# A change to a kernel

A Trainium2 kernel in raw Bass. Each change is traced through the code before it is run; then its result is given, and at the end why.

## The inputs

The reference program's inputs, by name, type and shape:

~~~text
L0_attn_inp: float32 [8, 512, 128]
L0_attn_W_logA: float32 [16, 1, 8]
L0_attn_b_logA: float32 [16, 1]
L0_attn_W_XBC: float32 [16, 136, 8]
L0_attn_b_XBC: float32 [16, 136]
L0_attn_W_gate: float32 [16, 8, 8]
L0_attn_b_gate: float32 [16, 8]
L0_attn_W_out: float32 [128, 128]
L0_attn_b_out: float32 [128]
L0_ffn_wqkv: float32 [2, 128, 1536]
L0_ffn_q_scale: float32 [2, 64]
L0_ffn_k_scale: float32 [2, 64]
L0_ffn_wo: float32 [2, 512, 128]
L0_ffn_ln_g: float32 [2, 128]
L0_ffn_ln_b: float32 [2, 128]
L0_ffn_w1: float32 [2, 128, 682]
L0_ffn_b1: float32 [2, 682]
L0_ffn_w2: float32 [2, 341, 128]
L0_ffn_b2: float32 [2, 128]
~~~

## The kernel

This version passes the check below. Parts that the changes do not touch are left out, as marked.

~~~python
from contextlib import ExitStack
import concourse.bass as bass
from concourse import mybir
F32 = mybir.dt.float32
BF16 = mybir.dt.bfloat16
ALU = mybir.AluOpType
ACT = mybir.ActivationFunctionType
AX = mybir.AxisListType
NB, T, D = 8, 512, 128
P = 128
NT = T // P
MH, CH, NS = 16, D // 16, 64
PAIRS = MH // 2
HQ = 4
XW = 160
PARTS = 80
EPS = 1e-5
HEADS, DH, WIN, DEPTH = 8, 64, 64, 2
HID = D * 4 * 2 // 3
F_QKV, F_O, F_1 = 0, 1536, 2048
F_2 = F_1 + 2 * HID
F_N = F_2 + 3 * P
FADE_N = (NT - 2) * D
OUT_AT, TURN_AT, TURN1_AT, LOG_A_AT = 1, 5, 8, 10
C_ID, C_CAUSAL, C_MASK, C_MASK0, C_CENTRE, C_NAT, C_OWN, C_HEADS = 0, 128, 256, 384, 512, 640, 768, 1024
C_SCAN = C_HEADS + 2 * MH
C_TAB = C_SCAN + T
C_SEL = C_TAB + 4 * NT * 64
C_NSEL = C_SEL + MH * P
C_N = C_NSEL + MH * P
W_B, W_C, W_X, W_G, W_O, W_LA, W_BB, W_BC, W_BG, W_BLA = 0, 1024, 2048, 2176, 2304, 2432, 2448, 2456, 2464, 2465
W_N = 2466
def mixer_phase(nc, x, wm, rows, consts, X1, XT):
    with ExitStack() as ctx:
        def sb(name, shape, dt=F32):
            return ctx.enter_context(nc.sbuf_tensor(name, shape, dt))
        def sem(name):
            return ctx.enter_context(nc.semaphore(name))
        cst = sb("m_const", [P, C_TAB])
        w = sb("m_w", [P, W_N])
        bias_x = sb("m_bias_x", [P, D])
        bias_o = sb("m_bias_o", [P, D])
        ident_b = sb("m_ident_b", [P, P], BF16)
# ... lines 44 to 51 left out
        centred = [sb(f"m_centred{n}", [P, NT, D]) for n in range(2)]
        csq = [sb(f"m_csq{n}", [P, NT, D]) for n in range(2)]
        square_sums = [sb(f"m_square_sums{n}", [P, NT]) for n in range(2)]
        var_eps = [sb(f"m_var_eps{n}", [P, NT]) for n in range(2)]
        rstd = [sb(f"m_rstd{n}", [P, NT]) for n in range(2)]
        xn = [sb(f"m_xn{n}", [P, NT, D]) for n in range(2)]
        xnT = sb("m_xnT", [P, T])
        log_a = sb("m_log_a", [MH, T])
        cum = sb("m_cum", [MH, T])
        rest1 = sb("m_rest1", [MH, T])
        rest2 = sb("m_rest2", [MH, T])
        part2 = sb("m_part2", [MH, T], BF16)
        cum_parts = sb("m_cum_parts", [P, T], BF16)
# ... lines 65 to 67 left out
        BT = sb("m_BT", [P, PAIRS, T])
        sel_f = BT[:, :, :].rearrange("p a t -> p (a t)")
        CT = sb("m_CT", [P, PAIRS, T])
        decay = sb("m_decay", [P, 4, T])
        AG = sb("m_AG", [P, 4, T])
        B_tok = sb("m_B_tok", [P, NT - 1, PAIRS * P])
        from_start = sb("m_from_start", [P, T])
# ... lines 75 to 77 left out
        gate = sb("m_gate", [P, T])
        y_gated = sb("m_y_gated", [P, T])
        y_inter = sb("m_y_inter", [P, T - P])
        x_plus = sb("m_x_plus", [P, T])
        psP = [ctx.enter_context(nc.psum_tensor(f"m_ring{i}", [P, 512], F32)) for i in range(2)]
        psD = [ctx.enter_context(nc.psum_tensor(f"m_diff{i}", [P, 512], F32)) for i in range(2)]
        psG = [ctx.enter_context(nc.psum_tensor(f"m_G{i}", [P, 512], F32)) for i in range(2)]
        psY = ctx.enter_context(nc.psum_tensor("m_Y", [P, 512], F32))
        psI = ctx.enter_context(nc.psum_tensor("m_I", [P, 512], F32))
# ... lines 87 to 92 left out
        def counted(name, n):
            return name, sem("m_" + name), n
        s_const, s_setup, s_x = sem("m_s_const"), sem("m_s_setup"), sem("m_s_x")
        norm_names = ("mean", "centred", "csq", "ve", "rstd", "xn")
        norm_done = [{k: counted(f"{k}{n}_done", 2 if k in ("mean", "ve") else 1) for k in norm_names} for n in range(2)]
        xT_full, xnT_done = counted("xT_full", 1), counted("xnT_done", 1)
        la_full, la_done, cum_done = counted("la_full", 1), counted("la_done", 1), counted("cum_done", 1)
        part_done = counted("part_done", 4)
        rest_done = counted("rest_done", 2)
        xb_done, xs_done = counted("xb_done", 1), counted("xs_done", 1)
        bc_done, gate_done = counted("bc_done", 2 * PAIRS), counted("gate_done", 1)
        start_done, fade_done = counted("start_done", 1), counted("fade_done", 1)
        diff_full, decay_done = counted("diff_full", MH), counted("decay_done", MH)
        g_full, ag_done, y_full = counted("g_full", MH), counted("ag_done", MH), counted("y_full", MH)
        bt_done, xf_done, delta_done = counted("bt_done", 6), counted("xf_done", 1), counted("delta_done", 3)
        state_done, i_full, mix_done = counted("state_done", 4), counted("i_full", 1), counted("mix_done", 4)
        plus_done, o_full, x1_done = counted("plus_done", 1), counted("o_full", 1), counted("x1_done", 1)
        x1T_full, xT2_done = counted("x1T_full", 1), counted("xT2_done", 1)
        def has(eng, c, s, k=None):
            _, semaphore, n = c
            assert k is None or k > -n
            eng.wait_ge(semaphore, (s + 1) * n + (n if k is None else k))
        read_by = {"X": (xb_done, 1), "gate": (gate_done, 1), "start": (start_done, 1), "fade": (fade_done, 1)}
        read_by |= {k + str(p): (bc_done, 2 * p + i + 1) for p in range(PAIRS) for i, k in enumerate("BC")}
# ... lines 117 to 121 left out
        def ring_wait_free(eng, name, s):
            b, u = ring_use(name)
            before, k = read_by[ring[b::2][u - 1]]
            has(eng, before, s, k if u else k - before[2])
            return psP[b]
        def ring_wait_full(eng, name, s):
            b, u = ring_use(name)
            eng.wait_ge(ring_full[b], (s + 1) * uses[b] + u + 1)
            return psP[b]
        def filled(mm, name):
            mm.then_inc(ring_full[ring_use(name)[0]], 1)
        producers = {
            "pe": [xT_full, la_full, diff_full, g_full, y_full, i_full, o_full, x1T_full],
            "act": [norm_done[0]["csq"], norm_done[1]["csq"], xnT_done, la_done, part_done, xs_done, bc_done, gate_done,
                    start_done, fade_done, decay_done, bt_done, xT2_done],
            "dve": [norm_done[n][k] for n in range(2) for k in ("mean", "centred", "ve", "xn")]
                   + [cum_done, rest_done, xb_done, ag_done, xf_done, delta_done, state_done, mix_done, x1_done],
            "pool": [norm_done[0]["rstd"], norm_done[1]["rstd"], plus_done],
        }
        def credit(eng, who):
            for _, semaphore, n in producers[who]:
                eng.sem_inc(semaphore, n)
        def over_sequences(eng, first, body, last):
            first()
            body(0, False, True)
            with eng.Fori(1, NB - 1) as s:
                body(s, True, True)
            body(NB - 1, True, False)
            last()
        block = ctx.enter_context(nc.Block())
        @block.sync
        def _(sp):
            sp.dma_start(cst[:, :], consts[:, 0:C_TAB]).then_inc(s_const, 16)
            sp.dma_start(w[:, :], wm).then_inc(s_const, 16)
            sp.dma_start(sel_f, consts[:, C_SEL:C_N]).then_inc(s_const, 16)
            sp.dma_start(bias_x[:, :], rows[0:1, :].broadcast_to([P, D])).then_inc(s_const, 16)
            sp.dma_start(bias_o[:, :], rows[1:2, :].broadcast_to([P, D])).then_inc(s_const, 16)
            for s in range(NB):
                if s:
                    sp.wait_ge(s_x, 16 * s)
                sp.dma_start(X1[:, s * NT:(s + 1) * NT, :],
                             x[s].rearrange("(t p) d -> p t d", p=P)).then_inc(s_x, 16)
        @block.tensor
        def _(pe):
            credit(pe, "pe")
            for b in range(2):
                pe.sem_inc(ring_full[b], uses[b])
            pe.wait_ge(s_setup, 9)
            def turn_norm(n, s):
                has(pe, norm_done[n]["xn"], s)
                for t in range(NT):
                    mm = pe.transpose(psI[:, t * P:(t + 1) * P], xn[n][:, t, :], ident)
                mm.then_inc((xT_full, x1T_full)[n][1], 1)
            def turn_first(s):
                has(pe, xT2_done, s - 1, 0)
                has(pe, la_done, s - 1)
                turn_norm(0, s)
            def log_a_of(s):
                has(pe, xnT_done, s)
                pe.matmul(psI[0:MH, :], w[:, W_LA:W_LA + MH], xnT[:, :], start=True, stop=True).then_inc(la_full[1], 1)
            def project_out(s):
                has(pe, mix_done, s)
                for t in range(NT):
                    mm = pe.matmul(psI[:, t * P:(t + 1) * P], y_gated[:, t * P:(t + 1) * P], w[:, W_O:W_O + D],
                                   start=True, stop=True)
                mm.then_inc(o_full[1], 1)
            def turn_second(s):
                has(pe, x1_done, s)
                turn_norm(1, s)
            def intra(h, s):
                g, j = h // HQ, h % HQ
                has(pe, ag_done, s, h + 1)
                if h == 0:
                    has(pe, xs_done, s)
                    has(pe, mix_done, s, 0)
                for c in range(NT):
                    mm = pe.matmul(psY[32 * g:32 * g + 32, c * P:(c + 1) * P],
                                   x_spread[:, c * HQ + g, 32 * j:32 * j + 32], AG[:, h % 4, c * P:(c + 1) * P],
                                   start=(j == 0 and c == 0), stop=(j == HQ - 1), skip_group_check=True)
                mm.then_inc(y_full[1], 1)
            def states(i, s, after):
                if i < 6:
# ... lines 204 to 218 left out
                elif i >= 12 and i < 15:
# ... lines 220 to 233 left out
                    if c == NT - 2:
                        mm.then_inc(i_full[1], 1)
            def first():
                turn_first(0)
                log_a_of(0)
            def body(s, before, after):
                has(pe, xnT_done, s)
                bank = ring_wait_free(pe, "X", s)
                for t in range(NT):
                    mm = pe.matmul(bank[:, t * P:(t + 1) * P], xnT[:, t * P:(t + 1) * P], w[:, W_X:W_X + D],
                                   start=True, stop=True)
                filled(mm, "X")
                for p in range(PAIRS):
                    for k, off in (("B", W_B), ("C", W_C)):
                        bank = ring_wait_free(pe, f"{k}{p}", s)
                        filled(pe.matmul(bank[:, :], w[:, off + p * P:off + (p + 1) * P], xnT[:, :], start=True,
                                         stop=True), f"{k}{p}")
                    if before and p == OUT_AT:
                        project_out(s - 1)
                    if before and p == TURN_AT:
                        turn_second(s - 1)
                bank = ring_wait_free(pe, "gate", s)
                filled(pe.matmul(bank[:, :], w[:, W_G:W_G + D], xnT[:, :], start=True, stop=True), "gate")
                has(pe, part_done, s)
                bank = ring_wait_free(pe, "start", s)
                filled(pe.matmul(bank[:, :], nat_b[0:PARTS, :], cum_parts[0:PARTS, :], start=True, stop=True), "start")
# ... lines 260 to 269 left out
                for h in range(MH):
# ... lines 271 to 283 left out
                    for c in range(NT):
                        cols = slice(c * P, (c + 1) * P)
                        mm = pe.matmul(psD[h % 2][:, cols], cum_parts[0:PARTS, cols], nsel_b[0:PARTS, h, :],
                                       start=False, stop=(c == NT - 1), skip_group_check=True)
                    mm.then_inc(diff_full[1], 1)
                    if after and h == TURN1_AT:
                        turn_first(s + 1)
                    if after and h == LOG_A_AT:
                        log_a_of(s + 1)
                    states(h, s, after)
                    if h:
                        intra(h - 1, s)
                intra(MH - 1, s)
            def last():
                project_out(NB - 1)
                turn_second(NB - 1)
            over_sequences(pe, first, body, last)
        @block.scalar
        def _(act):
            credit(act, "act")
            act.wait_ge(s_const, 80)
            act.activation(ident_b[:, :], cst[:, C_ID:C_ID + P], ACT.Copy).then_inc(s_setup, 1)
            act.activation(nat_b[:, :], cst[:, C_NAT:C_NAT + P], ACT.Copy).then_inc(s_setup, 1)
            act.activation(causal_b[:, :, :], cst[:, C_CAUSAL:C_CAUSAL + P].unsqueeze(1).broadcast_to([P, NT, P]),
                           ACT.Copy).then_inc(s_setup, 1)
            act.activation(heads_b[:, :], cst[:, C_HEADS:C_HEADS + 2 * MH], ACT.Copy).then_inc(s_setup, 1)
            act.activation(sel_b[:, :, :].rearrange("p h i -> p (h i)"), sel_f[:, 0:MH * P], ACT.Copy).then_inc(s_setup, 1)
            act.activation(nsel_b[:, :, :].rearrange("p h i -> p (h i)"), sel_f[:, MH * P:], ACT.Copy).then_inc(s_setup, 1)
            act.wait_ge(s_setup, 9)
            def squares(n, s):
                done = norm_done[n]
                has(act, done["centred"], s)
                has(act, done["ve"], s, -1)
                act.activation(csq[n][:, :, :], centred[n][:, :, :], ACT.Square).then_inc(done["csq"][1], 1)
            def xnT_of(s):
                has(act, xT_full, s)
                act.activation(xnT[:, :], psI[:, :], ACT.Copy).then_inc(xnT_done[1], 1)
            def log_a_of(s):
                has(act, la_full, s)
                has(act, cum_done, s, 0)
                act.activation(log_a[:, :], psI[0:MH, :], ACT.Identity,
                               bias=w[0:MH, W_BLA:W_BLA + 1]).then_inc(la_done[1], 1)
            def second_norm(s):
                has(act, x1T_full, s)
                act.activation(XT[:, bass.ds(s * T, T)], psI[:, :], ACT.Copy).then_inc(xT2_done[1], 1)
            def first():
                squares(0, 0)
                xnT_of(0)
                log_a_of(0)
            def body(s, before, after):
                has(act, cum_done, s)
                has(act, diff_full, s, 0)
                act.activation(cum_parts[0:MH, :], cum[:, :], ACT.Copy).then_inc(part_done[1], 1)
                has(act, xb_done, s)
                has(act, y_full, s, 0)
                has(act, xf_done, s, 0)
                act.activation(x_spread[:, :, :].rearrange("p a (h x) -> p a h x", x=40)[:, :, :, 0:CH],
                               x_biased[:, :].rearrange("p (a h x) -> p a h x", h=HQ, x=CH),
                               ACT.Silu).then_inc(xs_done[1], 1)
                has(act, g_full, s, 0)
                has(act, i_full, s, 0)
                for p in range(PAIRS):
                    for k, off, to in (("B", W_BB, BT), ("C", W_BC, CT)):
                        bank = ring_wait_full(act, f"{k}{p}", s)
                        act.activation(to[:, p, :], bank[:, :], ACT.Silu,
                                       bias=w[:, off + p:off + p + 1]).then_inc(bc_done[1], 1)
                    if p == 1:
                        has(act, rest_done, s, 1)
                        act.activation(part2[:, :], rest1[:, :], ACT.Copy).then_inc(part_done[1], 1)
                        act.activation(cum_parts[32:32 + MH, :], rest1[:, :], ACT.Copy).then_inc(part_done[1], 1)
                    if p == 2 and before:
                        squares(1, s - 1)
                    if p == 4:
                        has(act, rest_done, s, 2)
                        act.activation(cum_parts[64:64 + MH, :], rest2[:, :], ACT.Copy).then_inc(part_done[1], 1)
                    if p == TURN_AT and before:
                        second_norm(s - 1)
                bank = ring_wait_full(act, "gate", s)
                has(act, mix_done, s, 0)
                act.activation(gate[:, :], bank[:, :], ACT.Identity, bias=w[:, W_BG:W_BG + 1]).then_inc(gate_done[1], 1)
                bank = ring_wait_full(act, "start", s)
                act.activation(from_start[:, :], bank[:, :], ACT.Exp).then_inc(start_done[1], 1)
                bank = ring_wait_full(act, "fade", s)
                has(act, state_done, s, 0)
                act.activation(fades[:, :], bank[:, 0:FADE_N + (NT - 1) * MH], ACT.Exp).then_inc(fade_done[1], 1)
                for h in range(MH):
                    has(act, diff_full, s, h + 1)
                    has(act, ag_done, s, h - 3)
                    act.activation(decay[:, h % 4, :], psD[h % 2][:, :], ACT.Exp).then_inc(decay_done[1], 1)
                    if h < 6:
                        bank = ring_wait_full(act, f"Bt{h}", s)
                        has(act, delta_done, s, 0)
                        act.activation(B_tok[:, h // 2, (h % 2) * 512:(h % 2) * 512 + 512], bank[:, :],
                                       ACT.Copy).then_inc(bt_done[1], 1)
                    if after and h == 4:
                        squares(0, s + 1)
                    if after and h == TURN1_AT:
                        xnT_of(s + 1)
                    if after and h == LOG_A_AT:
                        log_a_of(s + 1)
            def last():
                squares(1, NB - 1)
                second_norm(NB - 1)
            over_sequences(act, first, body, last)
        @block.gpsimd
        def _(pool):
            credit(pool, "pool")
            pool.memset(half_neg[:, :], -0.5).then_inc(s_setup, 1)
            pool.memset(cum_parts[:, :], 0.0).then_inc(s_setup, 1)
            pool.memset(x_spread[:, :, :], 0.0).then_inc(s_setup, 1)
            pool.wait_ge(s_setup, 9)
            def inverse_root(n, s):
                has(pool, norm_done[n]["ve"], s)
                pool.tensor_tensor(rstd[n][:, :], var_eps[n][:, :], half_neg[:, :],
                                   ALU.pow).then_inc(norm_done[n]["rstd"][1], 1)
            def body(s, before, after):
                if before:
                    inverse_root(1, s - 1)
                pool.wait_ge(s_x, (s + 1) * 16)
                has(pool, x1_done, s, 0)
                pool.tensor_tensor(x_plus[:, :].rearrange("p (t d) -> p t d", d=D), X1[:, bass.ds(s * NT, NT), :],
                                   bias_o[:, :].unsqueeze(1).broadcast_to([P, NT, D]), ALU.add).then_inc(plus_done[1], 1)
                if after:
                    inverse_root(0, s + 1)
            over_sequences(pool, lambda: inverse_root(0, 0), body, lambda: inverse_root(1, NB - 1))
        @block.vector
        def _(dve):
            credit(dve, "dve")
            dve.wait_ge(s_const, 80)
            dve.wait_ge(s_setup, 9)
            def norm(n, s, step):
                done = norm_done[n]
                tiles = X1[:, bass.ds(s * NT, NT), :]
                def spread(v):
                    return v.unsqueeze(2).broadcast_to([P, NT, D])
                if step == 0:
                    dve.nop(nofuse=True)
                    dve.tensor_reduce(sums[n][:, :], tiles, AX.X, ALU.add).then_inc(done["mean"][1], 1)
                    has(dve, done["mean"], s, 1)
                    dve.tensor_scalar(mean[n][:, :], sums[n][:, :], 1 / D, None, ALU.mult).then_inc(done["mean"][1], 1)
                elif step == 1:
                    has(dve, done["mean"], s)
                    has(dve, done["csq"], s, 0)
                    has(dve, done["xn"], s, 0)
                    dve.tensor_tensor(centred[n][:, :, :], tiles, spread(mean[n][:, :]),
                                      ALU.subtract).then_inc(done["centred"][1], 1)
                elif step == 2:
                    has(dve, done["csq"], s)
                    dve.tensor_reduce(square_sums[n][:, :], csq[n][:, :, :], AX.X, ALU.add).then_inc(done["ve"][1], 1)
                    has(dve, done["ve"], s, 1)
                    dve.tensor_scalar(var_eps[n][:, :], square_sums[n][:, :], 1 / D, EPS, ALU.mult,
                                      ALU.add).then_inc(done["ve"][1], 1)
                else:
                    has(dve, (xnT_done, xT2_done)[n], s, 0)
                    has(dve, done["rstd"], s)
                    dve.tensor_tensor(xn[n][:, :, :], centred[n][:, :, :], spread(rstd[n][:, :]),
                                      ALU.mult).then_inc(done["xn"][1], 1)
            def cumulate(s):
                has(dve, part_done, s, 0)
                has(dve, rest_done, s, 0)
                has(dve, la_done, s)
                dve.tensor_tensor_scan(cum[:, :], cst[0:MH, C_SCAN:C_SCAN + T], log_a[:, :], 0.0, ALU.mult,
                                       ALU.add).then_inc(cum_done[1], 1)
            def combine(s):
                has(dve, i_full, s)
                has(dve, start_done, s)
                dve.tensor_tensor(y_inter[:, :], psI[:, 0:T - P], from_start[:, P:], ALU.mult).then_inc(mix_done[1], 1)
                has(dve, gate_done, s)
                has(dve, mix_done, s, 1)
                dve.tensor_tensor(y_inter[:, :], y_inter[:, :], gate[:, P:], ALU.mult).then_inc(mix_done[1], 1)
                has(dve, y_full, s)
                dve.tensor_tensor(y_gated[:, :], psY[:, :], gate[:, :], ALU.mult).then_inc(mix_done[1], 1)
                has(dve, mix_done, s, 3)
                dve.tensor_tensor(y_gated[:, P:], y_gated[:, P:], y_inter[:, :], ALU.add).then_inc(mix_done[1], 1)
            def add_output(s):
                has(dve, plus_done, s)
                has(dve, o_full, s)
                dve.tensor_tensor(X1[:, bass.ds(s * NT, NT), :], psI[:, :].rearrange("p (t d) -> p t d", d=D),
                                  x_plus[:, :].rearrange("p (t d) -> p t d", d=D), ALU.add).then_inc(x1_done[1], 1)
                has(dve, x1_done, s)
                for step in range(4):
                    norm(1, s, step)
            def states(i, s):
                if i == 0:
                    has(dve, fade_done, s)
                    has(dve, xs_done, s)
                    spread = x_spread[:, 0:(NT - 1) * HQ, :].rearrange("p a (h x) -> p (a h) x", x=40)
                    dve.tensor_tensor(x_fade[:, :, :].rearrange("p c (h x) -> p (c h) x", x=CH), spread[:, :, 0:CH],
                                      fades[:, FADE_N:].unsqueeze(2).broadcast_to([P, (NT - 1) * MH, CH]),
                                      ALU.mult).then_inc(xf_done[1], 1)
                elif 7 <= i < 10:
                    c = i - 7
                    bank = ring_wait_full(dve, f"dS{c}", s)
                    to = state[:, 0, :, :] if c == 0 else delta[:, c, :, :]
                    dve.tensor_tensor(to, bank[:, 0:PAIRS * 32].rearrange("p (a b) -> p a b", b=32), own,
                                      ALU.mult).then_inc(delta_done[1], 1)
                elif i in (10, 11):
                    c = i - 9
# ... lines 482 to 486 left out
                    dve.tensor_tensor(halves(state[:, c, :, :]), halves(state[:, c - 1, :, :]),
                                      fades[:, (c - 1) * D:c * D].rearrange("p (g x) -> p g x", x=32).unsqueeze(2)
                                      .broadcast_to([P, HQ, 2, 32]), ALU.mult).then_inc(state_done[1], 1)
                    has(dve, state_done, s, 2 * c - 1)
                    dve.tensor_tensor(state[:, c, :, :], state[:, c, :, :], delta[:, c, :, :],
                                      ALU.add).then_inc(state_done[1], 1)
            def first():
                dve.wait_ge(s_x, 16)
                for step in range(4):
                    norm(0, 0, step)
                cumulate(0)
            def body(s, before, after):
                if before:
                    combine(s - 1)
                bank = ring_wait_full(dve, "X", s)
                has(dve, xs_done, s, 0)
                dve.tensor_tensor(x_biased[:, :].rearrange("p (t d) -> p t d", d=D), bank[:, :].rearrange("p (t d) -> p t d", d=D),
                                  bias_x[:, :].unsqueeze(1).broadcast_to([P, NT, D]), ALU.add).then_inc(xb_done[1], 1)
                has(dve, part_done, s, 1)
                has(dve, rest_done, s, 0)
                dve.tensor_tensor(rest1[:, :], cum[:, :], cum_parts[0:MH, :], ALU.subtract).then_inc(rest_done[1], 1)
                if before:
                    add_output(s - 1)
                has(dve, part_done, s, 3)
                has(dve, rest_done, s, 1)
                dve.tensor_tensor(rest2[:, :], rest1[:, :], part2[:, :], ALU.subtract).then_inc(rest_done[1], 1)
                for h in range(MH):
                    has(dve, g_full, s, h + 1)
                    has(dve, decay_done, s, h + 1)
                    has(dve, y_full, s, h - 3)
                    dve.tensor_tensor(AG[:, h % 4, :], psG[h % 2][:, :], decay[:, h % 4, :], ALU.mult).then_inc(ag_done[1], 1)
                    states(h, s)
                    if after:
                        if h == 1:
                            dve.wait_ge(s_x, (s + 2) * 16)
                        if h in (1, 2, 4, 6):
                            norm(0, s + 1, (1, 2, 4, 6).index(h))
                        if h == LOG_A_AT + 1:
                            cumulate(s + 1)
            def last():
                combine(NB - 1)
                add_output(NB - 1)
            over_sequences(dve, first, body, last)
def layers_phase(nc, wf, vecs, qk_scales, consts, XT):
    with ExitStack() as ctx:
        def sb(name, shape, dt=F32):
            return ctx.enter_context(nc.sbuf_tensor(name, shape, dt))
        def ps(name):
            return ctx.enter_context(nc.psum_tensor(name, [P, 512], F32))
        def sem(name):
            return ctx.enter_context(nc.semaphore(name))
# ... lines 538 to 563 left out
        PT = sb("f_PT", [P, 8, P])
# ... lines 565 to 580 left out
        def counted(name, n):
            return sem("f_" + name), n
        s_const, s_setup, s_w = sem("f_s_const"), sem("f_s_setup"), sem("f_s_w")
# ... lines 584 to 615 left out
        def credit(eng, who):
            for semaphore, n in producers[who]:
                eng.sem_inc(semaphore, n)
        def has(eng, c, G, k=None):
            l, s = G
            assert k is None or k > -c[1]
            eng.wait_ge(c[0], (l * NB + s + 1) * c[1] + (c[1] if k is None else k))
# ... lines 623 to 642 left out
        def f_slot(l, s, t, n, do):
            if (t, n) in slots:
                name, back = slots[t, n]
                G = seq_back(l, s, back)
# ... lines 647 to 661 left out
        def _(sp):
            sp.dma_start(cst[:, :], consts[:, 0:C_OWN]).then_inc(s_const, 16)
            sp.dma_start(tab[:, :, :, :].rearrange("p a t d -> p (a t d)"), consts[:, C_TAB:C_SEL]).then_inc(s_const, 16)
            credit(sp, "sp")
            def start(l):
                sp.wait_ge(y_done[0], l * NB + 1)
                sp.dma_start(w[:, :], wf[bass.ds(l, 1), :, :].rearrange("a p n -> (a p) n")).then_inc(s_w, 16)
                sp.dma_start(vec[:, :], vecs[bass.ds(l, 1), :, :].rearrange("a p n -> (a p) n")).then_inc(s_w, 16)
                sp.dma_start(scales[:, :, :].rearrange("p a d -> p (a d)"),
                             qk_scales[bass.ds(l, 1), :].broadcast_to([P, 2 * DH])).then_inc(s_w, 16)
            def body(l, s):
                for t in range(NT):
                    now = tile_back(l, s, t, 0)
                    if now:
                        G, u = now
                        has(sp, v_done, G, u + 1)
                        has(sp, pv_full, G, 2 * u - 6)
                        sp.dma_start(V_prev[WIN:P, u, :, :], V_here[0:WIN, u, :, :]).then_inc(shift_done[u][0], 16)
                        if u < NT - 1:
                            has(sp, pv_full, G, 2 * u - 4)
                            sp.dma_start(V_prev[0:WIN, u + 1, :, :], V_here[WIN:P, u, :, :]).then_inc(shift_done[u][0], 16)
            over_layers(sp, body, start)
# ... lines 684 to 903 left out
            def body(l, s):
                for t in range(NT):
                    now = tile_back(l, s, t, 0)
                    if not now:
                        f_slot(l, s, t, 2, half)
                    else:
                        G, u = now
                        for n, i in ((1, 1), (2, 0)):
                            if n == 2:
                                f_slot(l, s, t, 2, half)
                            part = slice(i * 512, (i + 1) * 512)
                            has(pool, sin_done, G, 2 * u + n)
                            has(pool, tk_full, G, u)
                            pool.tensor_tensor(qk_n[:, part], by_cos[:, part], by_sin[:, part],
                                               ALU.add).then_inc(rot_done[0], 1)
                        has(pool, ssq_done, G, 3 * u + 3)
                        has(pool, unit_done, G, u)
                        pool.tensor_tensor(rnorm[:, :], ssq_c[:, :], half_neg[:, :], ALU.pow).then_inc(rnorm_done[0], 1)
                        has(pool, rot_done, G, 2 * u + 2)
                        has(pool, rnorm_done, G, u + 1)
                        heads = qk_n[:, :].rearrange("p (h d) -> p h d", d=DH)
                        pool.tensor_tensor(heads, heads, rnorm[:, :].unsqueeze(2).broadcast_to([P, 2 * HEADS, DH]),
                                           ALU.mult).then_inc(unit_done[0], 1)
# ... lines 927 to 1036 left out
def output_phase(nc, consts, X1, XT, out):
    with ExitStack() as ctx:
        ident = ctx.enter_context(nc.sbuf_tensor("o_ident", [P, P], F32))
        back = ctx.enter_context(nc.sbuf_tensor("o_back", [P, 2, T], F32))
        banks = [ctx.enter_context(nc.psum_tensor(f"o_bank{i}", [P, 512], F32)) for i in range(2)]
        s_id, s_copied, s_turned, s_added, s_out = (ctx.enter_context(nc.semaphore("o_" + n)) for n in
# ... lines 1043 to 1045 left out
        def _(sp):
            sp.dma_start(ident[:, :], consts[:, C_ID:C_ID + P]).then_inc(s_id, 16)
            with sp.Fori(0, NB) as s:
                sp.wait_ge(s_added, s + 3)
                sp.dma_start(out[bass.ds(s, 1)].rearrange("a (t p) d -> p (a t) d", p=P),
                             X1[:, bass.ds(s * NT, NT), :]).then_inc(s_out, 16)
            sp.wait_ge(s_out, 16 * NB)
        @block.scalar
        def _(act):
            act.sem_inc(s_copied, 2)
            with act.Fori(0, NB // 2) as pair:
                for b in range(2):
                    s = pair * 2
                    act.wait_ge(s_turned, s + b + 1)
                    act.activation(back[:, b, :], XT[:, bass.ds((s + b) * T, T)], ACT.Copy).then_inc(s_copied, 1)
        @block.tensor
        def _(pe):
            pe.sem_inc(s_turned, 2)
            pe.wait_ge(s_id, 16)
            with pe.Fori(0, NB // 2) as pair:
                for b in range(2):
                    s = pair * 2
                    pe.wait_ge(s_copied, s + b + 3)
                    pe.wait_ge(s_added, s + b + 1)
                    for t in range(NT):
                        mm = pe.transpose(banks[b][:, t * P:(t + 1) * P], back[:, b, t * P:(t + 1) * P], ident[:, :])
                    mm.then_inc(s_turned, 1)
        @block.vector
        def _(dve):
            dve.sem_inc(s_added, 2)
            with dve.Fori(0, NB // 2) as pair:
                for b in range(2):
                    s = pair * 2
                    dve.wait_ge(s_turned, s + b + 3)
                    x = X1[:, bass.ds((s + b) * NT, NT), :]
                    dve.tensor_tensor(x, banks[b][:, :].rearrange("p (t d) -> p t d", d=D), x, ALU.add).then_inc(s_added, 1)
def program(nc, x, wm, rows, wf, vecs, qk_scales, consts, out):
    with ExitStack() as top:
        X1 = top.enter_context(nc.sbuf_tensor("X1", [P, NB * NT, D], F32))
        XT = top.enter_context(nc.sbuf_tensor("XT", [P, NB * T], F32))
# ... lines 1086 to 1127 left out
def kernel(**inputs):
# ... lines 1129 to 1134 left out
    wm = np.zeros((P, W_N), np.float32)
# ... lines 1136 to 1167 left out
    args = [nc.dram_tensor(k, v.shape, mybir.dt.from_np(v.dtype), kind="ExternalInput").ap() for k, v in arrays.items()]
    out = nc.dram_tensor("out", (NB, T, D), F32, kind="ExternalOutput").ap()
# ... lines 1170 to 1173 left out
~~~

## The check

Each version is built for the chip and then run in the instruction-level simulator with its race detector on. The run must end, and the outputs must be finite and agree with the reference within bounds. A version can fail by a data race, a semaphore race, a deadlock, NaN or inf, wrong values, a read of memory that it has not written, or a refusal by the build. The simulator fills memory that was never written with NaN and refuses most reads of bytes that still belong to an earlier tile.

## Change 1, to the kernel above

~~~diff
--- before.py
+++ after.py
@@ -3,6 +3,7 @@
 from concourse import mybir
 F32 = mybir.dt.float32
 BF16 = mybir.dt.bfloat16
+F32R = mybir.dt.float32r
 ALU = mybir.AluOpType
 ACT = mybir.ActivationFunctionType
 AX = mybir.AxisListType
@@ -28,8 +29,10 @@
 C_SEL = C_TAB + 4 * NT * 64
 C_NSEL = C_SEL + MH * P
 C_N = C_NSEL + MH * P
-W_B, W_C, W_X, W_G, W_O, W_LA, W_BB, W_BC, W_BG, W_BLA = 0, 1024, 2048, 2176, 2304, 2432, 2448, 2456, 2464, 2465
-W_N = 2466
+W_B, W_C, W_G, W_LA = 0, 1024, 2048, 2176
+W_SPLIT = W_LA + MH
+W_X, W_O, W_BB, W_BC, W_BG, W_BLA = (W_SPLIT + n for n in (0, 128, 256, 264, 272, 273))
+W_N = W_BLA + 1
 def mixer_phase(nc, x, wm, rows, consts, X1, XT):
     with ExitStack() as ctx:
         def sb(name, shape, dt=F32):
@@ -37,7 +40,8 @@
         def sem(name):
             return ctx.enter_context(nc.semaphore(name))
         cst = sb("m_const", [P, C_TAB])
-        w = sb("m_w", [P, W_N])
+        w_rest = sb("m_w_rest", [P, W_N - W_SPLIT])
+        w_parts = [sb(f"m_w_part{i}", [P, W_SPLIT], F32R) for i in range(2)]
         bias_x = sb("m_bias_x", [P, D])
         bias_o = sb("m_bias_o", [P, D])
         ident_b = sb("m_ident_b", [P, P], BF16)
@@ -56,6 +60,7 @@
         rstd = [sb(f"m_rstd{n}", [P, NT]) for n in range(2)]
         xn = [sb(f"m_xn{n}", [P, NT, D]) for n in range(2)]
         xnT = sb("m_xnT", [P, T])
+        xnT_parts = [sb(f"m_xnT_part{i}", [P, T], F32R) for i in range(2)]
         log_a = sb("m_log_a", [MH, T])
         cum = sb("m_cum", [MH, T])
         rest1 = sb("m_rest1", [MH, T])
@@ -68,6 +73,7 @@
         BT = sb("m_BT", [P, PAIRS, T])
         sel_f = BT[:, :, :].rearrange("p a t -> p (a t)")
         CT = sb("m_CT", [P, PAIRS, T])
+        w_whole = CT[:, :, :].rearrange("p a t -> p (a t)")[:, 0:W_SPLIT]
         decay = sb("m_decay", [P, 4, T])
         AG = sb("m_AG", [P, 4, T])
         B_tok = sb("m_B_tok", [P, NT - 1, PAIRS * P])
@@ -95,7 +101,7 @@
         s_const, s_setup, s_x = sem("m_s_const"), sem("m_s_setup"), sem("m_s_x")
         norm_names = ("mean", "centred", "csq", "ve", "rstd", "xn")
         norm_done = [{k: counted(f"{k}{n}_done", 2 if k in ("mean", "ve") else 1) for k in norm_names} for n in range(2)]
-        xT_full, xnT_done = counted("xT_full", 1), counted("xnT_done", 1)
+        xT_full, xnT_done, xnT_rest_done = counted("xT_full", 1), counted("xnT_done", 2), counted("xnT_rest_done", 1)
         la_full, la_done, cum_done = counted("la_full", 1), counted("la_done", 1), counted("cum_done", 1)
         part_done = counted("part_done", 4)
         rest_done = counted("rest_done", 2)
@@ -132,10 +138,10 @@
             mm.then_inc(ring_full[ring_use(name)[0]], 1)
         producers = {
             "pe": [xT_full, la_full, diff_full, g_full, y_full, i_full, o_full, x1T_full],
-            "act": [norm_done[0]["csq"], norm_done[1]["csq"], xnT_done, la_done, part_done, xs_done, bc_done, gate_done,
+            "act": [norm_done[0]["csq"], xnT_done, la_done, xs_done, bc_done,
                     start_done, fade_done, decay_done, bt_done, xT2_done],
             "dve": [norm_done[n][k] for n in range(2) for k in ("mean", "centred", "ve", "xn")]
-                   + [cum_done, rest_done, xb_done, ag_done, xf_done, delta_done, state_done, mix_done, x1_done],
+                   + [norm_done[1]["csq"], xnT_rest_done, part_done, gate_done, cum_done, rest_done, xb_done, ag_done, xf_done, delta_done, state_done, mix_done, x1_done],
             "pool": [norm_done[0]["rstd"], norm_done[1]["rstd"], plus_done],
         }
         def credit(eng, who):
@@ -152,7 +158,8 @@
         @block.sync
         def _(sp):
             sp.dma_start(cst[:, :], consts[:, 0:C_TAB]).then_inc(s_const, 16)
-            sp.dma_start(w[:, :], wm).then_inc(s_const, 16)
+            sp.dma_start(w_whole, wm[:, 0:W_SPLIT]).then_inc(s_const, 16)
+            sp.dma_start(w_rest[:, :], wm[:, W_SPLIT:]).then_inc(s_const, 16)
             sp.dma_start(sel_f, consts[:, C_SEL:C_N]).then_inc(s_const, 16)
             sp.dma_start(bias_x[:, :], rows[0:1, :].broadcast_to([P, D])).then_inc(s_const, 16)
             sp.dma_start(bias_o[:, :], rows[1:2, :].broadcast_to([P, D])).then_inc(s_const, 16)
@@ -166,7 +173,11 @@
             credit(pe, "pe")
             for b in range(2):
                 pe.sem_inc(ring_full[b], uses[b])
-            pe.wait_ge(s_setup, 9)
+            pe.wait_ge(s_setup, 11)
+            def product(out, at, n):
+                for i, (wp, xp) in enumerate(((0, 0), (0, 1), (1, 0))):
+                    mm = pe.matmul(out, w_parts[wp][:, at:at + n], xnT_parts[xp][:, :], start=(i == 0), stop=(i == 2))
+                return mm
             def turn_norm(n, s):
                 has(pe, norm_done[n]["xn"], s)
                 for t in range(NT):
@@ -177,12 +188,12 @@
                 has(pe, la_done, s - 1)
                 turn_norm(0, s)
             def log_a_of(s):
-                has(pe, xnT_done, s)
-                pe.matmul(psI[0:MH, :], w[:, W_LA:W_LA + MH], xnT[:, :], start=True, stop=True).then_inc(la_full[1], 1)
+                has(pe, xnT_rest_done, s)
+                product(psI[0:MH, :], W_LA, MH).then_inc(la_full[1], 1)
             def project_out(s):
                 has(pe, mix_done, s)
                 for t in range(NT):
-                    mm = pe.matmul(psI[:, t * P:(t + 1) * P], y_gated[:, t * P:(t + 1) * P], w[:, W_O:W_O + D],
+                    mm = pe.matmul(psI[:, t * P:(t + 1) * P], y_gated[:, t * P:(t + 1) * P], w_rest[:, W_O - W_SPLIT:W_O - W_SPLIT + D],
                                    start=True, stop=True)
                 mm.then_inc(o_full[1], 1)
             def turn_second(s):
@@ -238,22 +249,24 @@
                 log_a_of(0)
             def body(s, before, after):
                 has(pe, xnT_done, s)
+                has(pe, xnT_rest_done, s)
                 bank = ring_wait_free(pe, "X", s)
                 for t in range(NT):
-                    mm = pe.matmul(bank[:, t * P:(t + 1) * P], xnT[:, t * P:(t + 1) * P], w[:, W_X:W_X + D],
+                    mm = pe.matmul(bank[:, t * P:(t + 1) * P], xnT[:, t * P:(t + 1) * P], w_rest[:, W_X - W_SPLIT:W_X - W_SPLIT + D],
                                    start=True, stop=True)
                 filled(mm, "X")
+                if before:
+                    intra(MH - 1, s - 1)
                 for p in range(PAIRS):
                     for k, off in (("B", W_B), ("C", W_C)):
                         bank = ring_wait_free(pe, f"{k}{p}", s)
-                        filled(pe.matmul(bank[:, :], w[:, off + p * P:off + (p + 1) * P], xnT[:, :], start=True,
-                                         stop=True), f"{k}{p}")
+                        filled(product(bank[:, :], off + p * P, P), f"{k}{p}")
                     if before and p == OUT_AT:
                         project_out(s - 1)
                     if before and p == TURN_AT:
                         turn_second(s - 1)
                 bank = ring_wait_free(pe, "gate", s)
-                filled(pe.matmul(bank[:, :], w[:, W_G:W_G + D], xnT[:, :], start=True, stop=True), "gate")
+                filled(product(bank[:, :], W_G, D), "gate")
                 has(pe, part_done, s)
                 bank = ring_wait_free(pe, "start", s)
                 filled(pe.matmul(bank[:, :], nat_b[0:PARTS, :], cum_parts[0:PARTS, :], start=True, stop=True), "start")
@@ -293,15 +306,15 @@
                     states(h, s, after)
                     if h:
                         intra(h - 1, s)
-                intra(MH - 1, s)
             def last():
+                intra(MH - 1, NB - 1)
                 project_out(NB - 1)
                 turn_second(NB - 1)
             over_sequences(pe, first, body, last)
         @block.scalar
         def _(act):
             credit(act, "act")
-            act.wait_ge(s_const, 80)
+            act.wait_ge(s_const, 96)
             act.activation(ident_b[:, :], cst[:, C_ID:C_ID + P], ACT.Copy).then_inc(s_setup, 1)
             act.activation(nat_b[:, :], cst[:, C_NAT:C_NAT + P], ACT.Copy).then_inc(s_setup, 1)
             act.activation(causal_b[:, :, :], cst[:, C_CAUSAL:C_CAUSAL + P].unsqueeze(1).broadcast_to([P, NT, P]),
@@ -309,31 +322,30 @@
             act.activation(heads_b[:, :], cst[:, C_HEADS:C_HEADS + 2 * MH], ACT.Copy).then_inc(s_setup, 1)
             act.activation(sel_b[:, :, :].rearrange("p h i -> p (h i)"), sel_f[:, 0:MH * P], ACT.Copy).then_inc(s_setup, 1)
             act.activation(nsel_b[:, :, :].rearrange("p h i -> p (h i)"), sel_f[:, MH * P:], ACT.Copy).then_inc(s_setup, 1)
-            act.wait_ge(s_setup, 9)
-            def squares(n, s):
-                done = norm_done[n]
+            act.activation(w_parts[0][:, :], w_whole, ACT.Copy).then_inc(s_setup, 1)
+            act.wait_ge(s_setup, 11)
+            def squares(s):
+                done = norm_done[0]
                 has(act, done["centred"], s)
                 has(act, done["ve"], s, -1)
-                act.activation(csq[n][:, :, :], centred[n][:, :, :], ACT.Square).then_inc(done["csq"][1], 1)
+                act.activation(csq[0][:, :, :], centred[0][:, :, :], ACT.Square).then_inc(done["csq"][1], 1)
             def xnT_of(s):
                 has(act, xT_full, s)
+                act.activation(xnT_parts[0][:, :], psI[:, :], ACT.Copy).then_inc(xnT_done[1], 1)
                 act.activation(xnT[:, :], psI[:, :], ACT.Copy).then_inc(xnT_done[1], 1)
             def log_a_of(s):
                 has(act, la_full, s)
                 has(act, cum_done, s, 0)
                 act.activation(log_a[:, :], psI[0:MH, :], ACT.Identity,
-                               bias=w[0:MH, W_BLA:W_BLA + 1]).then_inc(la_done[1], 1)
+                               bias=w_rest[0:MH, W_BLA - W_SPLIT:W_BLA - W_SPLIT + 1]).then_inc(la_done[1], 1)
             def second_norm(s):
                 has(act, x1T_full, s)
                 act.activation(XT[:, bass.ds(s * T, T)], psI[:, :], ACT.Copy).then_inc(xT2_done[1], 1)
             def first():
-                squares(0, 0)
+                squares(0)
                 xnT_of(0)
                 log_a_of(0)
             def body(s, before, after):
-                has(act, cum_done, s)
-                has(act, diff_full, s, 0)
-                act.activation(cum_parts[0:MH, :], cum[:, :], ACT.Copy).then_inc(part_done[1], 1)
                 has(act, xb_done, s)
                 has(act, y_full, s, 0)
                 has(act, xf_done, s, 0)
@@ -343,25 +355,14 @@
                 has(act, g_full, s, 0)
                 has(act, i_full, s, 0)
                 for p in range(PAIRS):
-                    for k, off, to in (("B", W_BB, BT), ("C", W_BC, CT)):
+                    for k, off, to in (("B", W_BB - W_SPLIT, BT), ("C", W_BC - W_SPLIT, CT)):
                         bank = ring_wait_full(act, f"{k}{p}", s)
                         act.activation(to[:, p, :], bank[:, :], ACT.Silu,
-                                       bias=w[:, off + p:off + p + 1]).then_inc(bc_done[1], 1)
-                    if p == 1:
-                        has(act, rest_done, s, 1)
-                        act.activation(part2[:, :], rest1[:, :], ACT.Copy).then_inc(part_done[1], 1)
-                        act.activation(cum_parts[32:32 + MH, :], rest1[:, :], ACT.Copy).then_inc(part_done[1], 1)
-                    if p == 2 and before:
-                        squares(1, s - 1)
-                    if p == 4:
-                        has(act, rest_done, s, 2)
-                        act.activation(cum_parts[64:64 + MH, :], rest2[:, :], ACT.Copy).then_inc(part_done[1], 1)
+                                       bias=w_rest[:, off + p:off + p + 1]).then_inc(bc_done[1], 1)
                     if p == TURN_AT and before:
                         second_norm(s - 1)
-                bank = ring_wait_full(act, "gate", s)
+                bank = ring_wait_full(act, "start", s)
                 has(act, mix_done, s, 0)
-                act.activation(gate[:, :], bank[:, :], ACT.Identity, bias=w[:, W_BG:W_BG + 1]).then_inc(gate_done[1], 1)
-                bank = ring_wait_full(act, "start", s)
                 act.activation(from_start[:, :], bank[:, :], ACT.Exp).then_inc(start_done[1], 1)
                 bank = ring_wait_full(act, "fade", s)
                 has(act, state_done, s, 0)
@@ -376,13 +377,12 @@
                         act.activation(B_tok[:, h // 2, (h % 2) * 512:(h % 2) * 512 + 512], bank[:, :],
                                        ACT.Copy).then_inc(bt_done[1], 1)
                     if after and h == 4:
-                        squares(0, s + 1)
+                        squares(s + 1)
                     if after and h == TURN1_AT:
                         xnT_of(s + 1)
                     if after and h == LOG_A_AT:
                         log_a_of(s + 1)
             def last():
-                squares(1, NB - 1)
                 second_norm(NB - 1)
             over_sequences(act, first, body, last)
         @block.gpsimd
@@ -391,7 +391,7 @@
             pool.memset(half_neg[:, :], -0.5).then_inc(s_setup, 1)
             pool.memset(cum_parts[:, :], 0.0).then_inc(s_setup, 1)
             pool.memset(x_spread[:, :, :], 0.0).then_inc(s_setup, 1)
-            pool.wait_ge(s_setup, 9)
+            pool.wait_ge(s_setup, 11)
             def inverse_root(n, s):
                 has(pool, norm_done[n]["ve"], s)
                 pool.tensor_tensor(rstd[n][:, :], var_eps[n][:, :], half_neg[:, :],
@@ -409,8 +409,10 @@
         @block.vector
         def _(dve):
             credit(dve, "dve")
-            dve.wait_ge(s_const, 80)
-            dve.wait_ge(s_setup, 9)
+            dve.wait_ge(s_const, 96)
+            dve.wait_ge(s_setup, 10)
+            dve.tensor_tensor(w_parts[1][:, :], w_whole, w_parts[0][:, :].bitcast(F32), ALU.subtract).then_inc(s_setup, 1)
+            dve.wait_ge(s_setup, 11)
             def norm(n, s, step):
                 done = norm_done[n]
                 tiles = X1[:, bass.ds(s * NT, NT), :]
@@ -438,23 +440,30 @@
                     has(dve, done["rstd"], s)
                     dve.tensor_tensor(xn[n][:, :, :], centred[n][:, :, :], spread(rstd[n][:, :]),
                                       ALU.mult).then_inc(done["xn"][1], 1)
+            def rest_of_xnT(s):
+                has(dve, xnT_done, s)
+                has(dve, gate_done, s - 1)
+                dve.tensor_tensor(xnT_parts[1][:, :], psI[:, :], xnT_parts[0][:, :].bitcast(F32),
+                                  ALU.subtract).then_inc(xnT_rest_done[1], 1)
             def cumulate(s):
                 has(dve, part_done, s, 0)
                 has(dve, rest_done, s, 0)
                 has(dve, la_done, s)
                 dve.tensor_tensor_scan(cum[:, :], cst[0:MH, C_SCAN:C_SCAN + T], log_a[:, :], 0.0, ALU.mult,
                                        ALU.add).then_inc(cum_done[1], 1)
-            def combine(s):
-                has(dve, i_full, s)
-                has(dve, start_done, s)
-                dve.tensor_tensor(y_inter[:, :], psI[:, 0:T - P], from_start[:, P:], ALU.mult).then_inc(mix_done[1], 1)
-                has(dve, gate_done, s)
-                has(dve, mix_done, s, 1)
-                dve.tensor_tensor(y_inter[:, :], y_inter[:, :], gate[:, P:], ALU.mult).then_inc(mix_done[1], 1)
-                has(dve, y_full, s)
-                dve.tensor_tensor(y_gated[:, :], psY[:, :], gate[:, :], ALU.mult).then_inc(mix_done[1], 1)
-                has(dve, mix_done, s, 3)
-                dve.tensor_tensor(y_gated[:, P:], y_gated[:, P:], y_inter[:, :], ALU.add).then_inc(mix_done[1], 1)
+            def combine(s, step):
+                if step == 0:
+                    has(dve, i_full, s)
+                    has(dve, start_done, s)
+                    dve.tensor_tensor(y_inter[:, :], psI[:, 0:T - P], from_start[:, P:], ALU.mult).then_inc(mix_done[1], 1)
+                    has(dve, gate_done, s)
+                    has(dve, mix_done, s, 1)
+                    dve.tensor_tensor(y_inter[:, :], y_inter[:, :], gate[:, P:], ALU.mult).then_inc(mix_done[1], 1)
+                else:
+                    has(dve, y_full, s)
+                    dve.tensor_tensor(y_gated[:, :], psY[:, :], gate[:, :], ALU.mult).then_inc(mix_done[1], 1)
+                    has(dve, mix_done, s, 3)
+                    dve.tensor_tensor(y_gated[:, P:], y_gated[:, P:], y_inter[:, :], ALU.add).then_inc(mix_done[1], 1)
             def add_output(s):
                 has(dve, plus_done, s)
                 has(dve, o_full, s)
@@ -463,6 +472,10 @@
                 has(dve, x1_done, s)
                 for step in range(4):
                     norm(1, s, step)
+                    if step == 1:
+                        has(dve, norm_done[1]["centred"], s)
+                        dve.tensor_tensor(csq[1][:, :, :], centred[1][:, :, :], centred[1][:, :, :],
+                                          ALU.mult).then_inc(norm_done[1]["csq"][1], 1)
             def states(i, s):
                 if i == 0:
                     has(dve, fade_done, s)
@@ -494,22 +507,37 @@
                 dve.wait_ge(s_x, 16)
                 for step in range(4):
                     norm(0, 0, step)
+                rest_of_xnT(0)
                 cumulate(0)
             def body(s, before, after):
+                has(dve, fade_done, s, 0)
+                has(dve, diff_full, s, 0)
+                has(dve, rest_done, s, 0)
+                has(dve, cum_done, s)
+                dve.tensor_copy(cum_parts[0:MH, :], cum[:, :]).then_inc(part_done[1], 1)
                 if before:
-                    combine(s - 1)
+                    combine(s - 1, 0)
                 bank = ring_wait_full(dve, "X", s)
                 has(dve, xs_done, s, 0)
                 dve.tensor_tensor(x_biased[:, :].rearrange("p (t d) -> p t d", d=D), bank[:, :].rearrange("p (t d) -> p t d", d=D),
                                   bias_x[:, :].unsqueeze(1).broadcast_to([P, NT, D]), ALU.add).then_inc(xb_done[1], 1)
                 has(dve, part_done, s, 1)
-                has(dve, rest_done, s, 0)
                 dve.tensor_tensor(rest1[:, :], cum[:, :], cum_parts[0:MH, :], ALU.subtract).then_inc(rest_done[1], 1)
                 if before:
+                    combine(s - 1, 1)
+                has(dve, rest_done, s, 1)
+                dve.tensor_copy(part2[:, :], rest1[:, :]).then_inc(part_done[1], 1)
+                dve.tensor_copy(cum_parts[32:32 + MH, :], rest1[:, :]).then_inc(part_done[1], 1)
+                has(dve, part_done, s, 2)
+                dve.tensor_tensor(rest2[:, :], rest1[:, :], part2[:, :], ALU.subtract).then_inc(rest_done[1], 1)
+                has(dve, rest_done, s, 2)
+                dve.tensor_copy(cum_parts[64:64 + MH, :], rest2[:, :]).then_inc(part_done[1], 1)
+                if before:
                     add_output(s - 1)
-                has(dve, part_done, s, 3)
-                has(dve, rest_done, s, 1)
-                dve.tensor_tensor(rest2[:, :], rest1[:, :], part2[:, :], ALU.subtract).then_inc(rest_done[1], 1)
+                bank = ring_wait_full(dve, "gate", s)
+                has(dve, mix_done, s, 0)
+                dve.tensor_scalar(gate[:, :], bank[:, :], w_rest[:, W_BG - W_SPLIT:W_BG - W_SPLIT + 1], None,
+                                  ALU.add).then_inc(gate_done[1], 1)
                 for h in range(MH):
                     has(dve, g_full, s, h + 1)
                     has(dve, decay_done, s, h + 1)
@@ -521,10 +549,13 @@
                             dve.wait_ge(s_x, (s + 2) * 16)
                         if h in (1, 2, 4, 6):
                             norm(0, s + 1, (1, 2, 4, 6).index(h))
+                        if h == TURN1_AT:
+                            rest_of_xnT(s + 1)
                         if h == LOG_A_AT + 1:
                             cumulate(s + 1)
             def last():
-                combine(NB - 1)
+                combine(NB - 1, 0)
+                combine(NB - 1, 1)
                 add_output(NB - 1)
             over_sequences(dve, first, body, last)
 def layers_phase(nc, wf, vecs, qk_scales, consts, XT):
~~~

### Trace

1. The hunks in order:
   - Header: `F32R`; columns re-laid, W_SPLIT = 2192, W_X 2192, W_O 2320, W_BB 2448, W_BC 2456, W_BG 2464, W_BLA 2465, W_N 2466.
   - SBUF: `w` becomes `w_rest` [P,274] and two F32R `w_parts` [P,2192]; `xnT_parts` is added; `w_whole` aliases CT.
   - Semaphores: `xnT_done` counts 2, `xnT_rest_done` is new; credits of csq1, part_done, gate_done move to DVE.
   - Sync: six constant DMAs.
   - PE: `product` of three F32R matmuls; `intra(MH-1)` moves into the next body, after X.
   - ACT: one more setup copy; cum_parts copies, gate and the second squares are removed.
   - Pool: waits 11.
   - DVE: `w_parts[1]`, `rest_of_xnT`, `combine` in two steps, csq1, cum_parts copies, gate.

2. Do the setup counts close? s_const: cst, w_whole, w_rest, sel_f, bias_x, bias_o make 6 x 16 = 96; ACT and DVE wait 96. s_setup: ACT 7, pool 3, so DVE's wait for 10 needs all of them, and DVE's subtract brings 11. ACT's first CT write comes after `act.wait_ge(s_setup, 11)`, so `w_whole` in CT (2192 of 4096 columns) is read out before it is overwritten. PE and pool wait 11 as well. The count is exact.

3. Columns: `w_rest` receives `wm[:, W_SPLIT:]`, and each use subtracts W_SPLIT, with the largest index 273 of 274. How wm is filled lies in left-out lines of `kernel`; the printed array has W_N columns. Space: `w` grows from 9864 to 18632 bytes and `xnT_parts` adds 4096, 12864 bytes per partition in all. The printed tensors with estimates for the hidden ones reach about 191,000 bytes, against roughly 208 KiB usable by the Trainium skill's SBUF page. The gap is far over 5 KiB.

4. Are the F32R operands legal? Both matmul operands are F32R, written by ACT (`ACT.Copy` to an F32R tile) and DVE (subtract to F32R); output is an fp32 bank of at most 512 columns. The low part is the source minus the bitcast high part, so hi·hi + hi·lo + lo·hi omits only lo·lo. The flags are start on i=0, stop on i=2, with no matmul between into that bank. Whether the write itself rounds is something the Trainium skill does not say; values then rest on a small rounding term.

5. `xnT_parts` before read: `xnT_of(0)` gives xnT_done 2+1, 2+2. `has(pe, xnT_done, s)` with n=2 asks 4 at s=0, so both ACT writes are done; `has(pe, xnT_rest_done, s)` covers part 1. `log_a_of` waits only on xnT_rest_done, but DVE issued that after `has(dve, xnT_done, s)`, so the order is transitive.

6. Overwrite of the parts: ACT writes part 0 for s+1 after xT_full(s+1), whose transposes follow the gate product of body s on PE; the Trainium skill's TensorE page states that matmuls complete in program order. DVE writes part 1 after `has(dve, gate_done, s - 1)` called with s+1, that is gate_done(s), which follows the last product. At s=0 the wait is for 1, the credit. Closed by those lines.

7. psI: could DVE's read in `rest_of_xnT` meet ACT's reads or a PE write? ACT's two copies finish before xnT_done is full, and the next psI write shown, the log_a product, waits on xnT_rest_done. PE at h=8 then runs states(8), a left-out branch, and intra(7), which writes psY. The hidden states lines for 12 to 14 are unchanged. No conflict appears in the printed lines.

8. Does h=8 lock? DVE finishes norm step 3 at h=6, AG 8, then waits xnT_done(s+1). ACT reaches `xnT_of` at h=8 after decay 8, needing ag_done 5 (h−3) and xT_full; PE `turn_first` at h=8 needs xn, xT2_done and la_done, all earlier. None waits on DVE's later work. log_a at h=10 needs rest done at h=8; cumulate at h=11 needs la_done from ACT h=10. Progress holds.

9. The moved `intra(15, s-1)`: it needs AG slot 3 and x_spread intact. DVE's AG h=3 waits `has(dve, y_full, s, h - 3)`, all 16 of the previous sequence; ACT's x_spread write waits `has(act, y_full, s, 0)`. Does PE reach it? It waits X's ring slot, then ag_done 16 of s-1, done in DVE body s-1. DVE combine step 1 waits y_full(s-1), and project_out at p=1 comes after, waiting mix_done. ACT needs y_full before B0, already issued. The last trip: `last` issues intra(15, 7) before project_out(7). No circle.

10. cum_parts on DVE, body s: the first copy waits fade_done and diff_full of s-1, closing the PE readers, and cum_done(s). part_done runs 1 (hi), 2 (part2), 3 (rows 32), 4 (rows 64). rest1 waits part_done 1; part2 waits rest_done 1; rest2 waits part_done 2, which is part2's own increment as the Vector queue is strict FIFO; rows 64 wait rest_done 2. The skill warns that a same-engine read after write needs a semaphore; each one here has it. Cumulate for s+1 waits the full part_done and rest_done, so cum, rest1 and rest2 are free. Row starts 32 and 64 are outputs only; no new instruction has two SBUF inputs in different quadrants.

11. csq1: the multiply waits centred(s), step 2 waits csq(s), and the prior reduce was waited by `has(dve, done["ve"], s, 1)`. The two removed ACT waits (centred and ve) are thus replaced. Pool's inverse_root(1, s-1) opens its body s, with plus_done(s-1) already given in body s-1.

12. Gate on DVE: ring full "gate", then `has(dve, mix_done, s, 0)`, after both combine steps of s-1. add_output before it needs o_full at PE p=1 and pool's rstd; PE passes p=5 once xn is done, then gate. PE's "start" needs part_done 4, given before add_output, and "fade" may wait on gate_done, which needs nothing later. ACT's from_start keeps `has(act, mix_done, s, 0)`. In combine(s-1, 0) the gate read waits gate_done(s-1). tensor_scalar takes a PSUM input and a [P,1] fp32 scalar, both legal for Vector.

13. Credits: each moved semaphore is credited by its new producer, xnT_done with 2. The riskiest new access is DVE's psI read in `rest_of_xnT`, closed by PE's `has(pe, xnT_rest_done, s)`. No fault follows from the printed lines; the residue is F32R handling and hidden lines. The forecast is a pass.

Verdict before the run: it passes the check (chance of passing: 82 in 100).

### Result

The version passed the check.

## Why change 1 passed

A near version failed with a data race:

~~~text
RaceCondition: Single-core race (core 0)
READ(m_cum) without proper synchronization with prior op WRITE(m_cum) which is DVE instruction #9, but this READ is only synchronized with DVE instructions through #8.
Prior Instruction I-2258 : DVE TensorScalarPtr wait:S[m_la_done]>=2 out=[dt.float32@m_cum_set:[[512, 16], [1, 512]]] in=[dt.float32@m_const_set+1056:[[1568, 16], [1, 512]], 0, dt.float32@m_log_a_set:[[512, 16], [1, 512]]] op0=AluOpType.mult reverse0=False op1=AluOpType.add reverse1=False apply_transpose=False is_tensor_scalar_addr=False is_scalar_tensor_tensor=True is_tensor_tensor_scan=True negate_second_output=False  update:S[m_cum_done]++1
[cut]
~~~

From that version to this one:

~~~diff
--- before.py
+++ after.py
@@ -514,4 +514,5 @@
                 has(dve, diff_full, s, 0)
                 has(dve, rest_done, s, 0)
+                has(dve, cum_done, s)
                 dve.tensor_copy(cum_parts[0:MH, :], cum[:, :]).then_inc(part_done[1], 1)
                 if before:
~~~

The change moves the copy of `cum` into `cum_parts[0:MH, :]` from ACT to DVE. The scan in `cumulate` also runs on DVE, so writer and reader now share one engine. The passing kernel had `has(act, cum_done, s)` before the ACT copy. The DVE read for `rest1` then followed through `part_done`. The change deletes that ACT wait with its block. It restores the order with `has(dve, cum_done, s)`, put just before `dve.tensor_copy(cum_parts[0:MH, :], cum[:, :])`.

The near version lacks only that line. Its message names the prior write: the scan, DVE #9, waiting `S[m_la_done]>=2`, which is s = 0 with one credit. The reader is cut off, but the copy is the first reader of `cum`, so it is likely that. Sync reached #8, likely the `xnT_parts[1]` subtract. Counting the setup subtract as 1 and leaving out the nop, it is the eighth DVE operation, and PE and ACT order it before `la_done`. The copy's other three waits, `fade_done`, `diff_full` and `rest_done`, were already met by credits at s = 0.

The deciding rule is in the message and in the Trainium skill's VectorE page: queue order does not make a same-engine read after write safe. Whether the chip reads correctly was not run.

The trace in hindsight. The forecast was right. Step 10 decided it: it cites "cum_done(s)" ahead of the first copy, then states that a same-engine read after write needs a semaphore and that each one here has it. Step 13 names the psI read as the riskiest access; the near version broke at the `cum` read that step 10 had closed. The recounts agree: 7 + 3 + 1 = 11 on `s_setup`, 6 x 16 = 96 on `s_const`, 9864 to 18632 bytes plus 4096, that is 12864. The pass settles, for the simulator, that the F32R operands of step 4 are accepted with values within the bounds and that the space of step 3 suffices; it does not show whether the F32R write itself rounds. The wm columns and space total in step 3, the states lines in step 7 and the fade slot in step 12 rested on left-out lines.

To carry over. When a copy moves onto the engine that writes its source, check that the wait deleted with the old block returns as a semaphore wait or an explicit drain on the new engine, since its queue order alone does not order the read after the write.
